# A change to a kernel

A Trainium2 kernel in raw Bass. Each change is traced through the code before it is run; then its result is given, and at the end why.

## The inputs

From the reference program:

~~~python
kernel_name = 'mk_flamingo_gated_d1_seqx_r8_6bb5d5'
~~~

The reference program's inputs, by name, type and shape:

~~~text
x: float32 [64, 128, 128]
ctx_1024: float32 [64, 77, 128]
mask_1x1xSxS2_ik0: int32 [1, 1, 128, 77]
g_xattn: float32 [1]
g_ffn: float32 [1]
L0_xattn_Wq: float32 [8, 8]
L0_xattn_Wk: float32 [8, 8]
L0_xattn_Wv: float32 [8, 8]
L0_xattn_Wo: float32 [128, 128]
L0_xattn_bo: float32 [128]
L0_ffn_shared_w1: float32 [256, 128]
L0_ffn_shared_w2: float32 [128, 256]
L0_ffn_expert_w1: float32 [8, 256, 128]
L0_ffn_expert_w2: float32 [8, 128, 256]
L0_ffn_router_w: float32 [8, 128]
L0_ffn_ln_gamma: float32 [128]
L0_ffn_ln_beta: float32 [128]
~~~

## The kernel

This version passes the check below. Parts that the changes do not touch are left out, as marked.

~~~python
import numpy as np
import concourse.bass as bass
from concourse import mybir
from contextlib import ExitStack
FP32 = mybir.dt.float32
BF16 = mybir.dt.bfloat16
I32 = mybir.dt.int32
FP32R = mybir.dt.float32r
ALU = mybir.AluOpType
ACT = mybir.ActivationFunctionType
AX = mybir.AxisListType
P = 128
B, SQ, D = 64, 128, 128
# ... lines 14 to 16 left out
GH = 4
# ... lines 18 to 20 left out
SP = SK + 1
RN = SP // 6
QB = 4
NQ = B // QB
XC = 8
E, F = 8, 256
FB = F // P
NE = E + 1
EPS = 1e-5
TOKENS = B * SQ
REGION = TOKENS + P
# ... lines 32 to 38 stand in the diff
BANK = 512
def ge(eng, sem, value):
    if not isinstance(value, int) or value > 0:
        eng.wait_ge(sem, value)
def build(nc, A):
    ctx = ExitStack()
    with ctx:
        def sb(name, shape, dt=FP32):
            return ctx.enter_context(nc.sbuf_tensor(name, shape, dt))
# ... lines 48 to 54 stand in the diff
        ones = sb("ones", [P, P])
# ... lines 56 to 70 left out
        WVO = sb("WVO", [P, D])
        gx = sb("gx", [P, 1])
        gf = sb("gf", [P, 1])
# ... lines 74 to 79 stand in the diff
        w2n = sb("w2n", [P, NE, F])
        wabs = sb("wabs", [P, NE, FB])
        half = sb("half", [P, NE, FB])
        nhalf = sb("nhalf", [P, NE, FB])
        wabs2 = sb("wabs2", [P, NE])
        half2 = sb("half2", [P, NE])
        nhalf2 = sb("nhalf2", [P, NE])
        work = sb("work", [P, NE * F])
        neg1 = work[:].rearrange("p (e b d) -> p e b d", e=NE, b=FB)
        W1T = sb("W1T", [P, NE, FB, P], BF16)
        W2T = sb("W2T", [P, NE, FB, P])
        rw = sb("rw", [E, D])
# ... lines 92 to 98 stand in the diff
        ve = sb("ve", [P, B])
        sd = sb("sd", [P, B])
        rstd = sb("rstd", [P, B])
        nmr = sb("nmr", [P, B])
        xn = sb("xn", [P, QB, D])
# ... lines 104 to 111 left out
        prob = sb("prob", [P, 2, 2, 2, GH, SP])
# ... lines 113 to 116 left out
        rrec = sb("rrec", [P, H])
# ... lines 118 to 152 stand in the diff
        cmp_k = sb("cmp_k", [P, E, TOKENS // P])
        cmp_t = sb("cmp_t", [P, NT, E])
        tile_f = sb("tile_f", [P, NT])
        tile_e = sb("tile_e", [P, NT], I32)
# ... lines 157 to 164 stand in the diff
        rest = sb("rest", [P, 2 * P])
# ... lines 166 to 169 left out
        x_in = [sem(f"x_in{c}") for c in range(XC)]
        w_in, ffw_in = sem("w_in"), sem("ffw_in")
        ctx_in = [sem("ctx_in0"), sem("ctx_in1")]
        pool_c, dve_c = sem("pool_step"), sem("dve_step")
# ... lines 174 to 180 stand in the diff
        mt_psum, mt_copied = sem("mt_psum"), sem("mt_copied")
        shifted, exp_done = sem("shifted"), sem("exp_done")
        pt_psum = [sem("pt_psum0"), sem("pt_psum1")]
        pt_copied = [sem("pt_copied0"), sem("pt_copied1")]
        pv_done, o_ready, proj_done, x1_done = sem("pv_done"), sem("o_ready"), sem("proj_done"), sem("x1_done")
        spread_psum, spread_copied = sem("spread_psum"), sem("spread_copied")
        x1_stats, kp_copied, kbd_ready = sem("x1_stats"), sem("kp_copied"), sem("kbd_ready")
# ... lines 188 to 199 stand in the diff
        zs_psum, zr_psum, silu_done, y_psum, y_sum, res_ready = (sem(x) for x in ("zs_psum", "zr_psum", "silu_done", "y_psum", "y_sum", "res_ready"))
        rrec_done = sem("rrec_done")
        out_done = [sem(f"out_done{k}") for k in range(SLOTS)]
        block = ctx.enter_context(nc.Block())
        N_W = 8 + 3
        @block.sync
# ... lines 206 to 212 stand in the diff
                ge(sp, prep_psum, 3 * (q - 2) + 2)
                sp.dma_start(ctxq[:, s], A["ctx"][bass.ds(q * QB, QB)].rearrange("b k d -> k b d")).then_inc(ctx_in[s], 16)
# ... lines 215 to 219 left out
            sp.wait_ge(tables_ready, 1)
# ... lines 221 to 228 stand in the diff
                    if not first:
                        sp.wait_ge(out_done[k], 32 * g)
                    for a in range(2):
                        row = sp.value_load(tile_row[0:1, bass.ds((g * SLOTS + k) * 2 + a, 1)], min_val=0, max_val=E * REGION)
                        sp.dma_start(tin[:, k, a, :], A["rows"][bass.ds(row, P), :]).then_inc(tile_in[k], 16)
# ... lines 234 to 239 left out
        def _(pool):
            n = [0]
            def step(ins):
                n[0] += 1
                ins.then_inc(pool_c, 1)
                pool.wait_ge(pool_c, n[0])
# ... lines 246 to 251 left out
            step(nc.gpsimd.affine_select(out=ident[:], in_=ident[:], compare_op=ALU.not_equal, fill=1.0,
                                         base=0, pattern=[[-1, P]], channel_multiplier=1))
            step(nc.gpsimd.memset(headsel[:], 1.0))
# ... lines 255 to 262 stand in the diff
                step(nc.gpsimd.memset(rank[:, i:i + 1], float(E - i)))
# ... lines 264 to 274 left out
            step(nc.gpsimd.affine_select(out=trib[:], in_=onesb[:], compare_op=ALU.is_ge, fill=0.0, base=-1,
                                         pattern=[[1, P]], channel_multiplier=-1))
            for i in range(NE):
                step(nc.gpsimd.memset(region0[:, i:i + 1], float(i * REGION)))
# ... lines 279 to 284 stand in the diff
            pool.wait_ge(bd_ready, 1)
            def own_columns(v):
                return bass.AP(v.tensor, v.offset, [list(v.ap[0]), [GH * GR, G], [GR + HD, GH], [1, HD]])
            def make_vm(b, j, s):
                ge(pool, pv_done, b - 1)
                nc.gpsimd.tensor_tensor(own_columns(vm[:, j % 2]),
# ... lines 291 to 298 stand in the diff
                    ins = nc.gpsimd.tensor_tensor(
# ... lines 300 to 302 left out
            def add_probs(b, s):
# ... lines 304 to 307 left out
                nc.gpsimd.tensor_tensor(part[:], p[:, :, 0:m], p[:, :, m:SP], ALU.add).then_inc(part_step, 1)
                pool.wait_ge(part_step, 2 * b + 1)
                nc.gpsimd.tensor_tensor(part[:, :, 0:RN], part[:, :, 0:RN], part[:, :, RN:2 * RN], ALU.add).then_inc(part_step, 1)
# ... lines 311 to 329 stand in the diff
                for j in range(QB):
# ... lines 331 to 336 left out
                        expand_keys(b + 1, q, s, j + 1)
# ... lines 338 to 346 stand in the diff
            for i2 in range((NQ - 4) // 2):
                quad(2 * i2 + 3, 1, i2 + 2)
                quad(2 * i2 + 4, 0, i2 + 3)
# ... lines 350 to 376 stand in the diff
                                                     in_=res[:, k, a, :], in_offset=None,
# ... lines 378 to 381 left out
        def _(dve):
            n = [0]
            def step(ins, signal=None):
                if signal is not None:
                    ins.then_inc(signal, 1)
                    dve.wait_ge(signal, 1)
                    return
                n[0] += 1
                ins.then_inc(dve_c, 1)
                dve.wait_ge(dve_c, n[0])
            def newton(v, inv):
# ... lines 393 to 395 left out
                step(nc.vector.tensor_tensor(inv, inv, sd[:], ALU.mult))
# ... lines 397 to 403 stand in the diff
            for bd, w in ((wq_bd, wq8), (wk_bd, wk8), (wv_bd, wv8)):
# ... lines 405 to 421 left out
            dve.wait_ge(wvo_psum, 1)
# ... lines 423 to 428 stand in the diff
            def prep_k(q):
                dve.wait_ge(kp_copied, 2 * q + 1)
                nc.vector.tensor_tensor(kp[1][:], PS[:, 6, 0:QB * SK], kp[0][:], ALU.subtract).then_inc(kp_copied, 1)
# ... lines 432 to 445 left out
            def sums(b, s):
# ... lines 447 to 451 left out
                nc.vector.tensor_copy(rinv[:, s], rrec[:].unsqueeze(2).broadcast_to([P, H, HD])).then_inc(rinv_done, 1)
            def normalise(b):
                dve.wait_ge(pv_done, b + 1)
                dve.wait_ge(spread_copied, b + 1)
# ... lines 456 to 482 stand in the diff
                if front:
                    take_max(b, 0)
                if mid:
                    copy_pt(b - 1, 1 - s, 0)
                if front:
                    take_max(b, 1)
                if mid:
                    copy_pt(b - 1, 1 - s, 1)
                if back:
                    normalise(b - 2)
                if mid:
                    sums(b - 1, 1 - s)
                if prep and j == 0:
# ... lines 496 to 508 stand in the diff
                    at = b if isinstance(b, int) else 2
# ... lines 510 to 514 left out
            for i2 in range((NQ - 4) // 2):
                quad(2 * i2 + 3, 1)
# ... lines 517 to 565 stand in the diff
            step(nc.vector.tensor_reduce(tiles_of[:, 0], cmp_k[:], AX.X, ALU.add))
# ... lines 567 to 579 left out
            step(nc.vector.tensor_reduce(tile_f[:], cmp_t[:], AX.X, ALU.add))
# ... lines 581 to 610 stand in the diff
                ge(dve, tileT_psum, n - 1)
# ... lines 612 to 661 left out
        def _(act):
# ... lines 663 to 679 left out
            nc.scalar.activation(tgf[:], gf[:], ACT.Tanh).then_inc(tanh_ready, 1)
            act.wait_ge(var_ready, 1)
            nc.scalar.activation(sd[:], ve[:], ACT.Sqrt).then_inc(sd_ready, 1)
# ... lines 683 to 701 stand in the diff
                                     bias=beta[:], scale=gamma[:]).then_inc(hT_copied, 1)
# ... lines 703 to 724 left out
            def exps(b, s, u):
# ... lines 726 to 728 left out
                ge(act, part_done, b - 1)
# ... lines 730 to 736 stand in the diff
            prep_ctx(0)
            prep_k(0)
            def quad(q, q2, last=False):
                for j in range(QB):
# ... lines 741 to 757 left out
                    if not last:
# ... lines 759 to 762 left out
                        elif j == 2:
# ... lines 764 to 769 stand in the diff
# ... lines 770 to 773 left out
# ... lines 774 to 808 stand in the diff
                ge(act, split_done, n - 1)
                nc.scalar.activation(hT[:, k % 2], PS[:, 6, 0:2 * P], ACT.Identity,
                                     bias=beta[:], scale=gamma[:]).then_inc(tileT_copied, 1)
# ... lines 812 to 843 left out
        def _(pe):
# ... lines 845 to 916 left out
            def spread_sums(b, s, maxima):
                pe.wait_ge(rinv_done, b + 1)
                ge(pe, mt_copied, maxima)
# ... lines 920 to 931 stand in the diff
                    ins = nc.tensor.transpose(PS[:, 6, j * P:(j + 1) * P], xn[:, j, :], ident[:])
                ins.then_inc(hT_psum, 1)
            def logits():
                for j in range(QB):
                    ins = nc.tensor.matmul(PS[:, 7, LG + j * E:LG + (j + 1) * E],
                                           hq[:, j * P:(j + 1) * P], RWT[:], start=True, stop=True)
                return ins
            for part_ in range(3):
                prep(0, 0, part_, 1)
            def step_of(b, s, j, front, mid, back, q=None, q2=None, arrived=None, prepare=False, preps=0, keys=0,
                        h_of=None, logits_of=None, hs=0):
                if front:
                    scores(b, j, q2, 0)
                if mid:
                    transpose_probs(b - 1, 1 - s, 0)
                if front:
                    scores(b, j, q2, 1)
                    ge(pe, prep_copied, preps)
                    ge(pe, kp_copied, keys)
                    ge(pe, hT_copied, hs)
                if back:
                    spread_sums(b - 2, s, 2 * min(b, B) if isinstance(b, int) else 2 * b)
                if front:
                    transpose_max(b, 0, back)
                if mid:
                    transpose_probs(b - 1, 1 - s, 1)
                if front:
                    shift(b, 0)
                if back:
                    weigh(b - 2, s, (0, 1))
                if front:
                    transpose_max(b, 1, back)
                if back:
                    weigh(b - 2, s, (2, 3))
                if front:
                    shift(b, 1)
                if prepare and j < 3:
                    pe.wait_ge(mt_copied, 2 * b + 2)
                    prep(q + 1, 1 - q2, j, arrived)
                if h_of is not None and j == 3:
# ... lines 972 to 978 stand in the diff
# ... lines 979 to 993 left out
# ... lines 994 to 1019 stand in the diff
# ... lines 1020 to 1085 left out
def kernel(**inputs):
# ... lines 1087 to 1090 left out
    for short, name in NAMES.items():
        a = np.ascontiguousarray(inputs[name])
        arrays[f"in_{short}"] = a
        args[short] = nc.dram_tensor(f"in_{short}", a.shape, mybir.dt.from_np(a.dtype), kind="ExternalInput").ap()
    args["out"] = nc.dram_tensor("out", (B, SQ, D), FP32, kind="ExternalOutput").ap()
    args["rows"] = nc.dram_tensor("rows", (E * REGION + P, ROW), FP32, kind="Internal").ap()
# ... lines 1097 to 1099 left out
~~~

## The check

Each version is built for the chip and then run in the instruction-level simulator with its race detector on. The run must end, and the outputs must be finite and agree with the reference within bounds. A version can fail by a data race, a semaphore race, a deadlock, NaN or inf, wrong values, a read of memory that it has not written, or a refusal by the build. The simulator fills memory that was never written with NaN and refuses most reads of bytes that still belong to an earlier tile. The race detector takes semaphore waits and drains, with what follows from them, as order. Queue order serves between TensorE's matmuls and transposes, except in the row-tile case below; on another engine it does not order a compute instruction's write after an earlier compute instruction's read, whatever the distance. It also counts as data races, when nothing orders them, two engines on one PSUM bank and 32-partition quadrant, reads included; two matmuls from different row tiles of one tiling mode into one bank and quadrant; and two Pool instructions in which different Q7 cores both read or both write the same 16 partitions, the cores being counted from each operand's start partition. A wait on an engine's compute instruction covers its earlier compute instructions. Most reads of SBUF or PSUM bytes last written under another tensor's name are refused, padding included.

## Change 1, to the kernel above

~~~diff
--- before.py
+++ after.py
@@ -32,7 +32,10 @@
 ROW = D + 4
 NT = -(-(TOKENS // P + E - 1) // 12) * 12
 LG = 384
-PAYS = 4
+RK = LG + QB * E
+WPART = 3
+WFIRST = 8
+NEARLY = 4
 SLOTS = 6
 NG = NT // 2 // SLOTS
 MASKED = -1e20
@@ -48,7 +51,7 @@
         def sem(name):
             return ctx.enter_context(nc.semaphore(name))
         PS = ctx.enter_context(nc.psum_tensor("PS", [P, 8, BANK], FP32))
-        X = sb("X", [P, B, D])
+        X = sb("X", [P, B, ROW])
         ctxq = sb("ctxq", [SK, 2, QB, D])
         ident = sb("ident", [P, P])
         identb = sb("identb", [P, P], BF16)
@@ -74,6 +77,10 @@
         tgx = sb("tgx", [P, 1])
         tgf = sb("tgf", [P, 1])
         bo = sb("bo", [P, D])
+        bo_part = sb("bo_part", [P, 3, D], BF16)
+        bo_rest = sb("bo_rest", [P, D])
+        bo3 = sb("bo3", [P, D], BF16)
+        ones3 = sb("ones3", [P, P], BF16)
         gamma = sb("gamma", [P, 1])
         beta = sb("beta", [P, 1])
         w1n = sb("w1n", [P, NE, FB, D])
@@ -92,7 +99,6 @@
         carrier = sb("carrier", [P, 1])
         dve_carrier = sb("dve_carrier", [P, 1])
         act_carrier = sb("act_carrier", [P, 1])
-        spare = sb("spare", [P, QB])
         RWT = sb("RWT", [P, E])
         st = sb("st", [P, B, 6])
         mv = sb("mv", [P, B, 2])
@@ -118,35 +124,32 @@
         rinv = sb("rinv", [P, 2, H, HD])
         rspread = sb("rspread", [P, P])
         oT = sb("oT", [P, P])
-        lg = sb("lg", [P, B, E])
-        lmax = sb("lmax", [P, B])
-        eq = sb("eq", [P, B, E])
+        lg = sb("lg", [P, QB, E])
+        lmax = sb("lmax", [P, QB])
+        eq = sb("eq", [P, QB, E])
         rank = sb("rank", [P, E])
-        best = sb("best", [P, B])
-        gate = sb("gate", [P, B, E])
-        topp = sb("topp", [P, B])
+        best = sb("best", [P, QB])
+        gate = sb("gate", [P, QB, E])
+        gsum = sb("gsum", [P, QB])
+        place = sb("place", [P, QB, E])
+        before = sb("before", [P, QB + 1, E])
         hq = sb("hq", [P, BANK])
         stq = sb("stq", [P, QB, 6])
         mvq = sb("mvq", [P, QB, 2])
         veq = sb("veq", [P, QB])
         invq = sb("invq", [P, QB])
-        rsq = sb("rsq", [P, QB])
-        nmq = sb("nmq", [P, QB])
         mhalf = sb("mhalf", [P, QB])
-        threehalf = sb("threehalf", [P, QB])
-        minus = sb("minus", [P, QB])
         sdq = sb("sdq", [P, QB])
         trib = sb("trib", [P, P], BF16)
         onesb = sb("onesb", [P, P], BF16)
-        eqb = sb("eqb", [P, B, E], BF16)
+        eqb = sb("eqb", [P, QB, E], BF16)
         region0 = sb("region0", [P, NE])
         num = sb("num", [P, NT])
         num_i = sb("num_i", [P, NT], I32)
         tok_i = sb("tok_i", [P, B], I32)
-        scan = sb("scan", [P, 2, B // 2, E])
-        free_row = sb("free_row", [P, 3, E])
+        free_row = sb("free_row", [P, E])
         counts = sb("counts", [P, E])
-        pos = sb("pos", [P, B])
+        pos = sb("pos", [P, QB])
         pos_i = sb("pos_i", [P, B], I32)
         tiles_of = sb("tiles_of", [P, 3, E])
         gap = sb("gap", [P, E])
@@ -157,8 +160,6 @@
         tile_row = sb("tile_row", [P, NT], I32)
         pad_row_i = sb("pad_row_i", [P, NE], I32)
         padding = sb("padding", [P, ROW])
-        pay = prob[:].rearrange("p a b c d e -> p (a b c d e)")[:, 0:PAYS * QB * ROW].rearrange("p (s b r) -> p s b r", s=PAYS, b=QB)
-        pay_i = sb("pay_i", [P, PAYS, QB], I32)
         tin = sb("tin", [P, SLOTS, 2, ROW])
         xh = sb("xh", [P, 2, 2, D])
         hT = sb("hT", [P, 2, 2 * P])
@@ -174,7 +175,7 @@
         consts_ready, var_ready, sd_ready, stats_ready = (sem(x) for x in ("consts_ready", "var_ready", "sd_ready", "stats_ready"))
         tanh_ready, bd_ready, wo_psum, wo_copied = (sem(x) for x in ("tanh_ready", "bd_ready", "wo_psum", "wo_copied"))
         wvo_psum, quantised, wT_psum, wT_copied = (sem(x) for x in ("wvo_psum", "quantised", "wT_psum", "wT_copied"))
-        xb_ready, top_ready, gexp_ready = (sem(x) for x in ("xb_ready", "top_ready", "gexp_ready"))
+        bo_ready, l_ready, gexp_ready = (sem(x) for x in ("bo_ready", "l_ready", "gexp_ready"))
         xn_ready, vm_ready = sem("xn_ready"), sem("vm_ready")
         prep_psum, prep_copied = sem("prep_psum"), sem("prep_copied")
         scores_ready, max_ready = sem("scores_ready"), sem("max_ready")
@@ -188,12 +189,10 @@
         mx_done, hi_done, part_step, part_done = sem("mx_done"), sem("hi_done"), sem("part_step"), sem("part_done")
         rsum_done, rinv_done, xhi_done = (sem(x) for x in ("rsum_done", "rinv_done", "xhi_done"))
         h_ready, hT_psum, hT_copied, logits_done = sem("h_ready"), sem("hT_psum"), sem("hT_copied"), sem("logits_done")
-        norm_step, logits_kept = sem("norm_step"), sem("logits_kept")
-        root_step = sem("root_step")
+        var_done, inv_done, root_done = sem("var_done"), sem("inv_done"), sem("root_done")
         eq_ready, ranks_psum, pos_ready, tables_ready = (sem(x) for x in ("eq_ready", "ranks_psum", "pos_ready", "tables_ready"))
-        pay_ready = sem("pay_ready")
         rw_psum, rw_copied = sem("rw_psum"), sem("rw_copied")
-        sorted_out = [sem(f"sorted_out{k}") for k in range(PAYS)]
+        sorted_out = sem("sorted_out")
         pads_out, carried, act_carried = sem("pads_out"), sem("carried"), sem("act_carried")
         tile_in = [sem(f"tile_in{k}") for k in range(SLOTS)]
         xh_ready, tileT_psum, tileT_copied, h_part, split_done = (sem(x) for x in ("xh_ready", "tileT_psum", "tileT_copied", "h_part", "split_done"))
@@ -206,7 +205,7 @@
         def _(sp):
             for c in range(XC):
                 n = B // XC
-                sp.dma_start(X[:, c * n:(c + 1) * n, :],
+                sp.dma_start(X[:, c * n:(c + 1) * n, 0:D],
                              A["x"][c * n:(c + 1) * n].rearrange("b q d -> q b d")).then_inc(x_in[c], 16)
             def load_ctx(q, s):
                 ge(sp, vm_ready, QB * (q - 1))
@@ -221,8 +220,7 @@
             for e in range(NE):
                 row = sp.value_load(pad_row_i[0:1, e:e + 1], min_val=0, max_val=E * REGION)
                 sp.dma_start(A["rows"][bass.ds(row, P), :], padding[:]).then_inc(pads_out, 16)
-            for k in range(PAYS):
-                sp.wait_ge(sorted_out[k], 16 * B // PAYS)
+            sp.wait_ge(sorted_out, 16 * B)
             sp.wait_ge(pads_out, 16 * NE)
             def group(g, first=False):
                 for k in range(SLOTS):
@@ -255,8 +253,7 @@
             band(headsel[:], [[-HD, H], [0, HD]], 0, HD - 1, 1)
             step(nc.gpsimd.memset(vm[:], 0.0))
             step(nc.gpsimd.memset(ones[:], 1.0))
-            for t, value in ((mhalf, -0.5), (threehalf, 1.5), (minus, -1.0)):
-                step(nc.gpsimd.memset(t[:], value))
+            step(nc.gpsimd.memset(mhalf[:], -0.5))
             step(nc.gpsimd.memset(nm[:], 0.0))
             step(nc.gpsimd.memset(prob[:], 0.0))
             for i in range(E):
@@ -279,6 +276,10 @@
             step(nc.gpsimd.iota(num_i[:], pattern=[[1, NT]], base=0, channel_multiplier=0))
             step(nc.gpsimd.tensor_copy(num[:], num_i[:]))
             step(nc.gpsimd.iota(tok_i[:], pattern=[[SQ, B]], base=0, channel_multiplier=1))
+            step(nc.gpsimd.tensor_copy(X[:, :, D + 3:ROW].bitcast(I32), tok_i[:].unsqueeze(2)))
+            step(nc.gpsimd.memset(ones3[:], 1.0))
+            step(nc.gpsimd.affine_select(out=ones3[:], in_=ones3[:], compare_op=ALU.is_ge, fill=0.0, base=2,
+                                         pattern=[[0, P]], channel_multiplier=-1))
             step(nc.gpsimd.memset(padding[:], 0.0))
             step(nc.gpsimd.memset(padding[:, ROW - 1:ROW].bitcast(I32), TOKENS))
             pool.sem_inc(consts_ready, 1)
@@ -291,8 +292,6 @@
                                         ctxq[:, s, j, :].rearrange("k (g i c) -> k g i c", g=G, i=GH),
                                         ones[0:SK, 0:P].rearrange("k (g i c) -> k g i c", g=G, i=GH),
                                         ALU.mult).then_inc(vm_ready, 1)
-                xb = X[:, bass.ds(b, 1), :].squeeze(1)
-                nc.gpsimd.tensor_tensor(xb, xb, bo[:], ALU.add).then_inc(xb_ready, 1)
             def expand_keys(b, q, s, j):
                 pool.wait_ge(kp_copied, 2 * (q + 1))
                 for w in range(2):
@@ -311,19 +310,15 @@
                 pool.wait_ge(part_step, 2 * b + 2)
                 nc.gpsimd.tensor_tensor(part[:, :, 0:RN], part[:, :, 0:RN], part[:, :, 2 * RN:3 * RN], ALU.add).then_inc(part_done, 1)
             def root(q):
-                ge(pool, root_step, 11 * q)
-                ge(pool, h_ready, q)
-                pool.wait_ge(norm_step, 3 * q + 3)
-                for k, (to, in0, in1, op) in enumerate((
-                        (invq, veq, mhalf, ALU.pow), (sdq, invq, invq, ALU.mult), (sdq, sdq, veq, ALU.mult),
-                        (sdq, sdq, mhalf, ALU.mult), (sdq, sdq, threehalf, ALU.add), (rsq, invq, sdq, ALU.mult),
-                        (nmq, mvq, rsq, ALU.mult), (nmq, nmq, minus, ALU.mult))):
-                    nc.gpsimd.tensor_tensor(to[:], in0[:, :, 0] if in0 is mvq else in0[:], in1[:], op).then_inc(root_step, 1)
-                    pool.wait_ge(root_step, 11 * q + k + 1)
-            def keep_root(q):
-                quad_ = slice(q * QB, (q + 1) * QB) if isinstance(q, int) else bass.ds(q * QB, QB)
-                nc.gpsimd.tensor_copy(rstd[:, quad_], rsq[:]).then_inc(root_step, 1)
-                nc.gpsimd.tensor_copy(nmr[:, quad_], nmq[:]).then_inc(root_step, 1)
+                pool.wait_ge(var_done, q + 1)
+                ge(pool, root_done, q)
+                nc.gpsimd.tensor_tensor(invq[:], veq[:], mhalf[:], ALU.pow).then_inc(inv_done, 1)
+            def row_of(idx):
+                return bass.IndirectOffsetOnAxis(ap=idx.bitcast(mybir.dt.uint32), axis=0)
+            def send_rows(b):
+                pool.wait_ge(pos_ready, b // QB + 1)
+                nc.gpsimd.indirect_dma_start(out=A["rows"][:, :], out_offset=row_of(pos_i[:, b:b + 1]),
+                                             in_=X[:, b, :], in_offset=None).then_inc(sorted_out, 16)
             def quad(q, s, arrived, last=False):
                 pool.wait_ge(xn_ready, q + 1)
                 pool.wait_ge(ctx_in[s], 16 * arrived)
@@ -338,9 +333,8 @@
                     elif not last:
                         expand_keys(b + 1, q + 1, 1 - s, 0)
                     make_vm(b, j, s)
-                    if j == 2 and not (isinstance(q, int) and q == 0):
-                        nc.gpsimd.tensor_tensor(spare[:], mhalf[:], mhalf[:], ALU.add).then_inc(root_step, 1)
-                        keep_root(q - 1)
+                    if b >= 3 * QB - 1:
+                        send_rows(b - (3 * QB - 1))
             expand_keys(0, 0, 0, 0)
             for q in range(3):
                 quad(q, q % 2, q // 2 + 1)
@@ -350,27 +344,16 @@
             quad(NQ - 1, 1, NQ // 2, last=True)
             add_probs(B - 1, 1)
             root(NQ - 1)
-            nc.gpsimd.tensor_tensor(spare[:], mhalf[:], mhalf[:], ALU.add).then_inc(root_step, 1)
-            keep_root(NQ - 1)
+            for b in range(B - (3 * QB - 1), B):
+                send_rows(b)
             def carry(n):
                 pool.wait_ge(carried, n + 1)
                 nc.gpsimd.tensor_tensor(carrier[:], rank[:, 0:1], rank[:, 0:1], ALU.add).then_inc(carried, 1)
             nc.gpsimd.memset(carrier[:], 0.0).then_inc(carried, 1)
-            def row_of(idx):
-                return bass.IndirectOffsetOnAxis(ap=idx.bitcast(mybir.dt.uint32), axis=0)
-            def sort_quad(q, s):
-                pool.wait_ge(pay_ready, q + 1)
-                carry(q)
-                for j in range(QB):
-                    nc.gpsimd.indirect_dma_start(out=A["rows"][:, :], out_offset=row_of(pay_i[:, s, j:j + 1]),
-                                                 in_=pay[:, s, j, :], in_offset=None).then_inc(sorted_out[s], 16)
-            with pool.Fori(0, NQ // PAYS) as i4:
-                for s in range(PAYS):
-                    sort_quad(PAYS * i4 + s, s)
             def group(g):
                 for k in range(SLOTS):
                     pool.wait_ge(res_ready, g * SLOTS + k + 1)
-                    carry(NQ + g * SLOTS + k)
+                    carry(g * SLOTS + k)
                     for a in range(2):
                         nc.gpsimd.indirect_dma_start(out=A["out"].rearrange("b q d -> (b q) d"),
                                                      out_offset=row_of(tin[:, k, a, ROW - 1:ROW]),
@@ -397,7 +380,7 @@
             for b in range(B):
                 if b % (B // XC) == 0:
                     dve.wait_ge(x_in[b // (B // XC)], 16)
-                ins = nc.vector.bn_stats(st[:, b, :], X[:, b, :])
+                ins = nc.vector.bn_stats(st[:, b, :], X[:, b, 0:D])
             step(ins)
             dve.wait_ge(w_in, 16 * N_W)
             dve.wait_ge(consts_ready, 1)
@@ -423,6 +406,17 @@
             step(nc.vector.tensor_scalar(WVO[:], PS[:, 0, 0:D], tgx[:], None, ALU.mult))
             dve.wait_ge(rw_psum, 1)
             step(nc.vector.tensor_copy(RWT[:], PS[:, 4, 0:E]), rw_copied)
+            def split_bias():
+                step(nc.vector.tensor_copy(free_row[:], region0[:, 0:E]))
+                step(nc.vector.tensor_copy(bo_part[:, 0], bo[:]))
+                step(nc.vector.tensor_tensor(bo_rest[:], bo[:], bo_part[:, 0], ALU.subtract))
+                step(nc.vector.tensor_copy(bo_part[:, 1], bo_rest[:]))
+                step(nc.vector.tensor_tensor(bo_rest[:], bo_rest[:], bo_part[:, 1], ALU.subtract))
+                step(nc.vector.tensor_copy(bo_part[:, 2], bo_rest[:]))
+                step(nc.vector.tensor_scalar(bo3[:], bo_part[:, 0], ident[:, 0:1], None, ALU.mult))
+                step(nc.vector.scalar_tensor_tensor(bo3[:], bo_part[:, 1], ident[:, 1:2], bo3[:], ALU.mult, ALU.add))
+                step(nc.vector.scalar_tensor_tensor(bo3[:], bo_part[:, 2], ident[:, 2:3], bo3[:], ALU.mult, ALU.add),
+                     bo_ready)
             def prep_x(q, qs):
                 dve.wait_ge(xhi_done, q + 1)
                 nc.vector.tensor_tensor(xT[1][:, qs], PS[:, 6, :], xT[0][:, qs].bitcast(FP32), ALU.subtract).then_inc(prep_copied, 1)
@@ -456,27 +450,88 @@
                 nc.vector.tensor_tensor(oT[:], PS[:, 7, 0:P], rspread[:], ALU.mult).then_inc(o_ready, 1)
             def residual(b, j):
                 dve.wait_ge(proj_done, b + 1)
-                dve.wait_ge(xb_ready, b + 1)
-                xb = X[:, bass.ds(b, 1), :].squeeze(1)
+                xb = X[:, b, 0:D]
                 nc.vector.tensor_tensor(xb, xb, PS[:, 7, 2 * P:3 * P], ALU.add).then_inc(x1_done, 1)
                 dve.wait_ge(x1_done, b + 1)
                 nc.vector.bn_stats(st[:, bass.ds(b, 1), :].squeeze(1), xb).then_inc(x1_stats, 1)
-            def then(ins, count):
-                ins.then_inc(norm_step, 1)
-                dve.wait_ge(norm_step, count)
             def statistics(q):
-                quad_ = slice(q * QB, (q + 1) * QB) if isinstance(q, int) else bass.ds(q * QB, QB)
                 dve.wait_ge(x1_stats, QB * (q + 1))
-                nc.vector.tensor_scalar(stq[:], st[:, quad_, :], 1.0, None, ALU.mult).then_inc(norm_step, 1)
-                dve.wait_ge(norm_step, 3 * q + 1)
-                nc.vector.tensor_scalar(dve_carrier[:], stq[:, 0, 0:1], 1.0, None, ALU.mult)
                 for j in range(QB):
-                    ins = nc.vector.bn_aggr(mvq[:, j, :], stq[:, j, :])
-                then(ins, 3 * q + 2)
-                then(nc.vector.tensor_scalar(veq[:], mvq[:, :, 1], 1.0 + EPS, EPS * EPS, ALU.mult, ALU.add), 3 * q + 3)
-            def keep_logits(q):
-                quad_ = slice(q * QB, (q + 1) * QB) if isinstance(q, int) else bass.ds(q * QB, QB)
-                nc.vector.tensor_copy(lg[:, quad_, :], PS[:, 7, LG:LG + QB * E].rearrange("p (b e) -> p b e", e=E)).then_inc(logits_kept, 1)
+                    ins = nc.vector.bn_aggr(mvq[:, j, :], st[:, q * QB + j, :])
+                step(ins)
+                ge(dve, inv_done, q)
+                nc.vector.tensor_scalar(veq[:], mvq[:, :, 1], 1.0 + EPS, EPS * EPS, ALU.mult, ALU.add).then_inc(var_done, 1)
+            def refine(q):
+                quad_ = slice(q * QB, (q + 1) * QB)
+                rs, nm_ = X[:, quad_, D], X[:, quad_, D + 1]
+                dve.wait_ge(inv_done, q + 1)
+                step(nc.vector.tensor_tensor(sdq[:], invq[:], invq[:], ALU.mult))
+                step(nc.vector.tensor_tensor(sdq[:], sdq[:], veq[:], ALU.mult))
+                step(nc.vector.tensor_scalar(sdq[:], sdq[:], -0.5, 1.5, ALU.mult, ALU.add))
+                step(nc.vector.tensor_tensor(rs, invq[:], sdq[:], ALU.mult))
+                nc.vector.scalar_tensor_tensor(nm_, mvq[:, :, 0], -1.0, rs, ALU.mult, ALU.mult).then_inc(root_done, 1)
+            def shape_of(t):
+                return t.unsqueeze(2).broadcast_to([P, QB, E])
+            def keep_logits(r):
+                ge(dve, gexp_ready, r)
+                step(nc.vector.tensor_copy(lg[:], PS[:, 7, LG:LG + QB * E].rearrange("p (b e) -> p b e", e=E)))
+            def below_top(r):
+                step(nc.vector.tensor_reduce(lmax[:], lg[:], AX.X, ALU.max))
+                nc.vector.tensor_tensor(lg[:], lg[:], shape_of(lmax[:]), ALU.subtract).then_inc(l_ready, 1)
+                dve.wait_ge(l_ready, r + 1)
+            def choose(r):
+                step(nc.vector.tensor_scalar(eq[:], lg[:], 0.0, None, ALU.is_equal))
+                step(nc.vector.tensor_tensor(eq[:], eq[:], rank[:].unsqueeze(1).broadcast_to([P, QB, E]), ALU.mult))
+                step(nc.vector.tensor_reduce(best[:], eq[:], AX.X, ALU.max))
+                nc.vector.tensor_tensor(eqb[:], eq[:], shape_of(best[:]), ALU.is_equal).then_inc(eq_ready, 1)
+            def keep_ranks(r):
+                step(nc.vector.tensor_copy(before[:], PS[:, 7, RK:RK + (QB + 1) * E].rearrange("p (b e) -> p b e", e=E)))
+            def place_rows(r):
+                quad_ = slice(r * QB, (r + 1) * QB)
+                step(nc.vector.tensor_tensor(place[:], before[:, 0:QB], free_row[:].unsqueeze(1).broadcast_to([P, QB, E]), ALU.add))
+                nc.vector.tensor_tensor(free_row[:], free_row[:], before[:, QB], ALU.add)
+                step(nc.vector.tensor_tensor(place[:], place[:], eqb[:], ALU.mult))
+                step(nc.vector.tensor_reduce(pos[:], place[:], AX.X, ALU.add))
+                nc.vector.tensor_copy(pos_i[:, quad_], pos[:])
+                dve.wait_ge(gexp_ready, r + 1)
+                step(nc.vector.tensor_reduce(gsum[:], gate[:], AX.X, ALU.add))
+                nc.vector.reciprocal(X[:, quad_, D + 2], gsum[:]).then_inc(pos_ready, 1)
+            w1p = [w1n[:, i:i + WPART] for i in range(0, NE, WPART)]
+            w2p = [w2n[:, i:i + WPART] for i in range(0, NE, WPART)]
+            def quantise(i, k):
+                r_ = slice(i * WPART, (i + 1) * WPART)
+                w1, w2 = w1p[i], w2p[i]
+                neg = work[:, 0:WPART * F].rearrange("p (e b d) -> p e b d", e=WPART, b=FB)
+                neg2 = work[:, 0:WPART * F].rearrange("p (e f) -> p e f", e=WPART)
+                if k == 0:
+                    if i == 0:
+                        dve.wait_ge(ffw_in, 16 * 4)
+                    step(nc.vector.tensor_reduce(wabs[:, r_], w1, AX.X, ALU.add, apply_absolute_value=True))
+                if k == 1:
+                    step(nc.vector.tensor_reduce(wabs2[:, r_], w2, AX.X, ALU.add, apply_absolute_value=True))
+                if k == 2:
+                    step(nc.vector.tensor_scalar(wabs[:, r_], wabs[:, r_], 1.0 / D, 1e-5, ALU.mult, ALU.max))
+                    step(nc.vector.tensor_scalar(wabs2[:, r_], wabs2[:, r_], 1.0 / F, 1e-5, ALU.mult, ALU.max))
+                    nc.vector.tensor_scalar(half[:, r_], wabs[:, r_], 0.5, None, ALU.mult)
+                    nc.vector.tensor_scalar(nhalf[:, r_], wabs[:, r_], -0.5, None, ALU.mult)
+                    nc.vector.tensor_scalar(half2[:, r_], wabs2[:, r_], 0.5, None, ALU.mult)
+                    step(nc.vector.tensor_scalar(nhalf2[:, r_], wabs2[:, r_], -0.5, None, ALU.mult))
+                    step(nc.vector.tensor_scalar(wabs2[:, r_], wabs2[:, r_], tgf[:], None, ALU.mult))
+                if k == 3:
+                    step(nc.vector.tensor_tensor(neg, w1, nhalf[:, r_].unsqueeze(3).broadcast_to(list(w1.shape)), ALU.is_lt))
+                if k == 4:
+                    step(nc.vector.tensor_tensor(w1, w1, half[:, r_].unsqueeze(3).broadcast_to(list(w1.shape)), ALU.is_gt))
+                if k == 5:
+                    step(nc.vector.tensor_tensor(w1, w1, neg, ALU.subtract))
+                if k == 6:
+                    step(nc.vector.tensor_tensor(neg2, w2, nhalf2[:, r_].unsqueeze(2).broadcast_to(list(w2.shape)), ALU.is_lt))
+                if k == 7:
+                    step(nc.vector.tensor_tensor(w2, w2, half2[:, r_].unsqueeze(2).broadcast_to(list(w2.shape)), ALU.is_gt))
+                if k == 8:
+                    step(nc.vector.tensor_tensor(w2, w2, neg2, ALU.subtract))
+                if k == 9:
+                    nc.vector.tensor_tensor(w2, w2, wabs2[:, r_].unsqueeze(2).broadcast_to(list(w2.shape)),
+                                            ALU.mult).then_inc(quantised, 1)
             prep_x(0, 0)
             prep_k(0)
             def step_of(b, s, j, front, mid, back, q=None, q2=None, prep=False, stats_of=None, logits_of=None):
@@ -496,13 +551,28 @@
                     prep_x(q + 1, 1 - q2)
                 if prep and j == 2:
                     prep_k(q + 1)
-                if back and j == 0 and logits_of is not None:
+                if j == 0 and logits_of is not None:
                     dve.wait_ge(proj_done, b - 1)
                     keep_logits(logits_of)
+                if j == 2 and logits_of is not None:
+                    dve.wait_ge(proj_done, b - 1)
+                    keep_ranks(logits_of)
                 if back:
                     residual(b - 2, (j + 2) % QB)
+                if j == 0 and logits_of is not None:
+                    below_top(logits_of)
                 if j == 1 and stats_of is not None:
                     statistics(stats_of)
+                if j == 1 and logits_of is not None:
+                    choose(logits_of)
+                if j == 2 and stats_of is not None:
+                    refine(stats_of)
+                if j == 3 and logits_of is not None:
+                    place_rows(logits_of)
+                if b == 0:
+                    split_bias()
+                if WFIRST <= b < WFIRST + 30:
+                    quantise((b - WFIRST) // 10, (b - WFIRST) % 10)
             def quad(q, q2, last=False):
                 for j in range(QB):
                     b = q * QB + j
@@ -517,49 +587,20 @@
                 quad(2 * i2 + 4, 0)
             quad(NQ - 1, 1, last=True)
             step_of(B, 0, 0, False, True, True, logits_of=NQ - 2)
-            step_of(B + 1, 1, 1, False, False, True, stats_of=NQ - 1)
-            def route(part_):
-                lo = part_ * B // 2
-                half_ = slice(lo, lo + B // 2)
-                shape = [P, B // 2, E]
-                l, q_ = lg[:, half_], eq[:, half_]
-                step(nc.vector.tensor_reduce(lmax[:, half_], l, AX.X, ALU.max))
-                step(nc.vector.tensor_tensor(l, l, lmax[:, half_].unsqueeze(2).broadcast_to(shape), ALU.subtract))
-                step(nc.vector.tensor_scalar(q_, l, 0.0, None, ALU.is_equal))
-                step(nc.vector.tensor_tensor(q_, q_, rank[:].unsqueeze(1).broadcast_to(shape), ALU.mult))
-                step(nc.vector.tensor_reduce(best[:, half_], q_, AX.X, ALU.max))
-                nc.vector.tensor_tensor(q_, q_, best[:, half_].unsqueeze(2).broadcast_to(shape), ALU.is_equal).then_inc(top_ready, 1)
-                dve.wait_ge(top_ready, part_ + 1)
-                nc.vector.tensor_copy(eqb[:, half_], q_).then_inc(eq_ready, 1)
-                dve.wait_ge(ranks_psum, part_ + 1)
-                cum = PS[:, 2 * part_, 0:B // 2 * E].rearrange("p (b e) -> p b e", e=E)
-                tot = PS[:, 2 * part_ + 1, 0:B // 2 * E].rearrange("p (b e) -> p b e", e=E)
-                step(nc.vector.tensor_copy(scan[:, 0], tot))
-                c, shift_by = 0, 1
-                while shift_by < B // 2:
-                    nc.vector.tensor_copy(scan[:, 1 - c, 0:shift_by], scan[:, c, 0:shift_by])
-                    step(nc.vector.tensor_tensor(scan[:, 1 - c, shift_by:], scan[:, c, shift_by:],
-                                                 scan[:, c, 0:B // 2 - shift_by], ALU.add))
-                    c, shift_by = 1 - c, 2 * shift_by
-                w = scan[:, 1 - c]
-                step(nc.vector.tensor_tensor(w, scan[:, c], tot, ALU.subtract))
-                step(nc.vector.tensor_tensor(w, w, cum, ALU.add))
-                step(nc.vector.tensor_tensor(w, w, free_row[:, part_].unsqueeze(1).broadcast_to(shape), ALU.add))
-                step(nc.vector.tensor_tensor(w, w, q_, ALU.mult))
-                nc.vector.tensor_tensor(free_row[:, part_ + 1], free_row[:, part_], scan[:, c, B // 2 - 1, :], ALU.add)
-                step(nc.vector.tensor_reduce(pos[:, half_], w, AX.X, ALU.add))
-                step(nc.vector.tensor_copy(pos_i[:, half_], pos[:, half_]))
-                dve.wait_ge(gexp_ready, part_ + 1)
-                step(nc.vector.tensor_reduce(topp[:, half_], gate[:, half_], AX.X, ALU.add))
-                nc.vector.reciprocal(topp[:, half_], topp[:, half_]).then_inc(pos_ready, 1)
-                dve.wait_ge(pos_ready, part_ + 1)
-            step(nc.vector.tensor_copy(free_row[:, 0], region0[:, 0:E]))
-            route(0)
-            dve.wait_ge(logits_done, NQ)
+            step_of(B + 1, 1, 1, False, False, True, stats_of=NQ - 1, logits_of=NQ - 2)
+            refine(NQ - 1)
+            dve.wait_ge(ranks_psum, 1)
+            keep_ranks(NQ - 2)
+            place_rows(NQ - 2)
+            dve.wait_ge(logits_done, 1)
             keep_logits(NQ - 1)
-            dve.wait_ge(logits_kept, NQ)
-            route(1)
-            step(nc.vector.tensor_tensor(counts[:], free_row[:, 2], region0[:, 0:E], ALU.subtract))
+            below_top(NQ - 1)
+            choose(NQ - 1)
+            dve.wait_ge(ranks_psum, 2)
+            keep_ranks(NQ - 1)
+            place_rows(NQ - 1)
+            dve.wait_ge(pos_ready, NQ)
+            step(nc.vector.tensor_tensor(counts[:], free_row[:], region0[:, 0:E], ALU.subtract))
             step(nc.vector.tensor_scalar(tile_f[:], num[:], float(P), None, ALU.mult))
             step(nc.vector.tensor_tensor(cmp_k[:], counts[:].unsqueeze(2).broadcast_to([P, E, TOKENS // P]),
                                          tile_f[:, 0:TOKENS // P].unsqueeze(1).broadcast_to([P, E, TOKENS // P]), ALU.is_gt))
@@ -581,30 +622,7 @@
             step(nc.vector.scalar_tensor_tensor(tile_f[:], num[:], float(P), tile_f[:], ALU.mult, ALU.add))
             step(nc.vector.tensor_scalar(tile_row[:], tile_f[:], float(E * REGION), None, ALU.min))
             nc.vector.tensor_copy(pad_row_i[:, E:NE], region0[:, E:NE])
-            step(nc.vector.tensor_copy(pad_row_i[:, 0:E], free_row[:, 2]), tables_ready)
-            dve.wait_ge(ffw_in, 16 * 4)
-            step(nc.vector.tensor_reduce(wabs[:], w1n[:], AX.X, ALU.add, apply_absolute_value=True))
-            step(nc.vector.tensor_reduce(wabs2[:], w2n[:], AX.X, ALU.add, apply_absolute_value=True))
-            step(nc.vector.tensor_scalar(wabs[:], wabs[:], 1.0 / D, 1e-5, ALU.mult, ALU.max))
-            step(nc.vector.tensor_scalar(wabs2[:], wabs2[:], 1.0 / F, 1e-5, ALU.mult, ALU.max))
-            for s, hh, nh in ((wabs, half, nhalf), (wabs2, half2, nhalf2)):
-                step(nc.vector.tensor_scalar(hh[:], s[:], 0.5, None, ALU.mult))
-                step(nc.vector.tensor_scalar(nh[:], s[:], -0.5, None, ALU.mult))
-            step(nc.vector.tensor_scalar(wabs2[:], wabs2[:], tgf[:], None, ALU.mult))
-            def quantise(w, s, hh, nh, neg, signal=None):
-                shape = list(w.shape)
-                step(nc.vector.tensor_tensor(neg, w, nh.broadcast_to(shape), ALU.is_lt))
-                step(nc.vector.tensor_tensor(w, w, hh.broadcast_to(shape), ALU.is_gt))
-                step(nc.vector.tensor_tensor(w, w, neg, ALU.subtract))
-                if s is not None:
-                    step(nc.vector.tensor_tensor(w, w, s.broadcast_to(shape), ALU.mult), signal)
-            quantise(w1n[:], None, half[:].unsqueeze(3), nhalf[:].unsqueeze(3), neg1)
-            quantise(w2n[:], wabs2[:].unsqueeze(2), half2[:].unsqueeze(2), nhalf2[:].unsqueeze(2),
-                     neg1.rearrange("p e b d -> p e (b d)"), quantised)
-            for e in range(NE):
-                dve.wait_ge(wT_psum, e + 1)
-                nc.vector.tensor_copy(W1T[:, e], PS[:, 2 * (e % 2), 0:F])
-                nc.vector.tensor_copy(W2T[:, e], PS[:, 2 * (e % 2) + 1, 0:F]).then_inc(wT_copied, 1)
+            step(nc.vector.tensor_copy(pad_row_i[:, 0:E], free_row[:]), tables_ready)
             def normalise_tile(g, k):
                 n = g * SLOTS + k
                 dve.wait_ge(tile_in[k], 32 * (g + 1))
@@ -683,19 +701,24 @@
             def make_xn(q):
                 for j in range(QB):
                     b = q * QB + j
-                    ins = nc.scalar.activation(xn[:, j, :], X[:, bass.ds(b, 1), :].squeeze(1), ACT.Identity,
-                                               bias=nmr[:, bass.ds(b, 1)], scale=rstd[:, bass.ds(b, 1)])
+                    ins = nc.scalar.activation(xn[:, j, :], X[:, b, 0:D], ACT.Identity,
+                                               bias=nmr[:, b:b + 1], scale=rstd[:, b:b + 1])
                 ins.then_inc(xn_ready, 1)
             def make_h(q):
-                act.wait_ge(root_step, 11 * q + 8)
+                act.wait_ge(root_done, q + 1)
                 for j in range(QB):
                     b = q * QB + j
-                    if j == 0:
-                        act.wait_ge(act_carried, q + 1)
-                        nc.scalar.copy(act_carrier[:], gx[:]).then_inc(act_carried, 1)
-                    ins = nc.scalar.activation(xn[:, j, :], X[:, bass.ds(b, 1), :].squeeze(1), ACT.Identity,
-                                               bias=nmq[:, j:j + 1], scale=rsq[:, j:j + 1])
+                    ins = nc.scalar.activation(xn[:, j, :], X[:, b, 0:D], ACT.Identity,
+                                               bias=X[:, b, D + 1:D + 2], scale=X[:, b, D:D + 1])
                 ins.then_inc(h_ready, 1)
+            def exp_logits(r):
+                act.wait_ge(l_ready, r + 1)
+                ge(act, pos_ready, r)
+                nc.scalar.activation(gate[:], lg[:], ACT.Exp).then_inc(gexp_ready, 1)
+            def copy_expert(e):
+                act.wait_ge(wT_psum, e + 1)
+                nc.scalar.copy(W1T[:, e], PS[:, 2 * (e % 2), 0:F])
+                nc.scalar.copy(W2T[:, e], PS[:, 2 * (e % 2) + 1, 0:F]).then_inc(wT_copied, 1)
             def copy_h(q):
                 act.wait_ge(hT_psum, q + 1)
                 nc.scalar.activation(hq[:], PS[:, 6, :], ACT.Identity,
@@ -730,7 +753,6 @@
                 nc.scalar.activation(prob[:, s, u, :, :, 0:SK],
                                      PS[:, 2 * u:2 * u + 2, 0:GK].rearrange("p g (i k) -> p g i k", k=SK), ACT.Exp,
                                      scale=float(1.0 / np.sqrt(HD))).then_inc(exp_done, 1)
-            nc.scalar.copy(act_carrier[:], gx[:]).then_inc(act_carried, 1)
             act.wait_ge(stats_ready, 1)
             make_xn(0)
             prep_x(0, 0)
@@ -764,6 +786,8 @@
                             prep_k(q + 1)
                     if j == 3 and not (isinstance(q, int) and q == 0):
                         copy_h(q - 1)
+                    if j == 2 and q >= 2:
+                        exp_logits(q - 2)
             for q in range(3):
                 quad(q, q % 2)
             for i2 in range((NQ - 4) // 2):
@@ -774,35 +798,14 @@
             copy_spread(B - 2)
             copy_pt(B - 1, 1, 1)
             copy_spread(B - 1)
+            for e in range(NEARLY):
+                copy_expert(e)
             make_h(NQ - 1)
+            exp_logits(NQ - 2)
             copy_h(NQ - 1)
-            def fill_pay(q, s):
-                quad_ = slice(q * QB, (q + 1) * QB) if isinstance(q, int) else bass.ds(q * QB, QB)
-                nc.scalar.copy(pay[:, s, :, 0:D], X[:, quad_, :])
-                for col, t in ((0, rstd), (1, nmr), (2, topp)):
-                    nc.scalar.copy(pay[:, s, :, D + col:D + col + 1], t[:, quad_].unsqueeze(2))
-                nc.scalar.copy(pay[:, s, :, D + 3:ROW].bitcast(I32), tok_i[:, quad_].unsqueeze(2))
-                nc.scalar.copy(pay_i[:, s], pos_i[:, quad_]).then_inc(pay_ready, 1)
-            def exp_logits(part_):
-                half_ = slice(part_ * B // 2, (part_ + 1) * B // 2)
-                act.wait_ge(top_ready, part_ + 1)
-                nc.scalar.activation(gate[:, half_], lg[:, half_], ACT.Exp).then_inc(gexp_ready, 1)
-            exp_logits(0)
-            act.wait_ge(pos_ready, 1)
-            act.wait_ge(root_step, 11 * NQ)
-            for s in range(PAYS):
-                fill_pay(s, s)
-            exp_logits(1)
-            for s in range(PAYS):
-                act.wait_ge(sorted_out[s], 16 * QB)
-                fill_pay(PAYS + s, s)
-            act.wait_ge(pos_ready, 2)
-            with act.Fori(0, NQ // PAYS - 2) as i4:
-                for s in range(PAYS):
-                    act.wait_ge(sorted_out[s], 16 * QB * (i4 + 2))
-                    act.wait_ge(act_carried, NQ + PAYS * i4 + s + 1)
-                    nc.scalar.copy(act_carrier[:], gx[:]).then_inc(act_carried, 1)
-                    fill_pay(PAYS * (i4 + 2) + s, s)
+            exp_logits(NQ - 1)
+            for e in range(NEARLY, NE):
+                copy_expert(e)
             def copy_tileT(g, k):
                 n = g * SLOTS + k
                 act.wait_ge(tileT_psum, n + 1)
@@ -920,12 +923,36 @@
                 ge(pe, spread_copied, b)
                 nc.tensor.matmul(PS[:, 6, P:2 * P], rinv[:, s].rearrange("p h d -> p (h d)"), ident[:],
                                  start=True, stop=True).then_inc(spread_psum, 1)
-            def project(b, logits_of=None):
+            def project(b, logits_of=None, ranks_of=None):
                 pe.wait_ge(o_ready, b + 1)
-                ins = nc.tensor.matmul(PS[:, 7, 2 * P:2 * P + D], oT[:], WVO[:], start=True, stop=True)
+                if b == 0:
+                    pe.wait_ge(bo_ready, 1)
+                nc.tensor.matmul(PS[:, 7, 2 * P:2 * P + D], oT[:], WVO[:], start=True, stop=False)
+                ins = nc.tensor.matmul(PS[:, 7, 2 * P:2 * P + D], ones3[:], bo3[:], start=False, stop=True)
                 if logits_of is not None:
+                    ge(pe, l_ready, logits_of)
                     ins = logits()
+                if ranks_of is not None:
+                    ins = count_ranks(ranks_of)
                 ins.then_inc(proj_done, 1)
+            def count_ranks(r):
+                pe.wait_ge(eq_ready, r + 1)
+                ge(pe, pos_ready, r)
+                of = eqb[:].rearrange("p b e -> p (b e)")
+                for n in range(QB):
+                    nc.tensor.matmul(PS[:, 7, RK + (n + 1) * E:RK + (QB + 1) * E], onesb[:], of[:, 0:(QB - n) * E],
+                                     start=n == 0, stop=False, skip_group_check=True)
+                return nc.tensor.matmul(PS[:, 7, RK:RK + QB * E], trib[:], of, start=False, stop=True,
+                                        skip_group_check=True)
+            def transpose_expert(e):
+                pe.wait_ge(quantised, e // WPART + 1)
+                ge(pe, wT_copied, e - 1)
+                for f in range(FB):
+                    nc.tensor.transpose(PS[:, 2 * (e % 2), f * P:(f + 1) * P], w1n[:, e, f, :], ident[:])
+                for f in range(FB):
+                    ins = nc.tensor.transpose(PS[:, 2 * (e % 2) + 1, f * P:(f + 1) * P],
+                                              w2n[:, e, f * P:(f + 1) * P], ident[:])
+                ins.then_inc(wT_psum, 1)
             def transpose_h(q):
                 pe.wait_ge(h_ready, q + 1)
                 for j in range(QB):
@@ -972,7 +999,7 @@
                     pe.wait_ge(mt_copied, 2 * b + 2)
                     transpose_h(h_of)
                 if back:
-                    project(b - 2, logits_of if j == 0 else None)
+                    project(b - 2, logits_of if j == 0 else None, logits_of if j == 2 else None)
             def quad(q, q2, arrived=None, last=False):
                 for j in range(QB):
                     b = q * QB + j
@@ -994,26 +1021,18 @@
             pe.wait_ge(hT_copied, NQ - 1)
             step_of(B, 0, 0, False, True, True, logits_of=NQ - 2)
             step_of(B + 1, 1, 1, False, False, True)
+            pe.wait_ge(x1_done, B)
+            count_ranks(NQ - 2).then_inc(ranks_psum, 1)
+            for e in range(NEARLY):
+                transpose_expert(e)
             pe.wait_ge(spread_copied, B)
             transpose_h(NQ - 1)
             pe.wait_ge(hT_copied, NQ)
-            pe.wait_ge(x1_done, B)
-            logits().then_inc(logits_done, NQ)
-            for part_ in range(2):
-                half_ = eqb[:, part_ * B // 2:(part_ + 1) * B // 2].rearrange("p b e -> p (b e)")
-                pe.wait_ge(eq_ready, part_ + 1)
-                nc.tensor.matmul(PS[:, 2 * part_, 0:B // 2 * E], trib[:], half_, start=True, stop=True)
-                nc.tensor.matmul(PS[:, 2 * part_ + 1, 0:B // 2 * E], onesb[:], half_, start=True, stop=True).then_inc(ranks_psum, 1)
-            pe.wait_ge(quantised, 1)
-            for e in range(NE):
-                if e >= 2:
-                    pe.wait_ge(wT_copied, e - 1)
-                for f in range(FB):
-                    nc.tensor.transpose(PS[:, 2 * (e % 2), f * P:(f + 1) * P], w1n[:, e, f, :], ident[:])
-                for f in range(FB):
-                    ins = nc.tensor.transpose(PS[:, 2 * (e % 2) + 1, f * P:(f + 1) * P],
-                                              w2n[:, e, f * P:(f + 1) * P], ident[:])
-                ins.then_inc(wT_psum, 1)
+            pe.wait_ge(pos_ready, NQ - 1)
+            logits().then_inc(logits_done, 1)
+            count_ranks(NQ - 1).then_inc(ranks_psum, 1)
+            for e in range(NEARLY, NE):
+                transpose_expert(e)
             def load_experts(first_tile, n):
                 return nc.values_load_multi_w_load_instructions(
                     tile_e[0:1, bass.ds(first_tile, n)], engines=[mybir.EngineType.PE], min_val=0, max_val=E - 1,
~~~

### Trace

1. The hunks in order.
- Constants: PAYS goes; RK = 416, WPART, WFIRST, NEARLY arrive.
- Buffers: X rows grow to ROW = 132. bo_part, bo_rest, bo3, ones3, gsum, place, before are new. lg, eq, gate, eqb, pos shrink to one quad; pay and scan go.
- Semaphores: bo_ready, l_ready, var_done, inv_done, root_done are new; sorted_out becomes one.
- SP: X loads go to 0:D, and one wait on 16*B replaces four.
- Pool: the token column and ones3 are set up, root keeps only the pow, and send_rows replaces sort_quad.
- DVE: split_bias, refine, per-quad routing and sliced quantise move into the steps.
- ACT: make_h reads X columns D and D+1; exp_logits runs per quad; copy_expert is new.
- PE: project adds a bias matmul, count_ranks uses bank 7 columns 416:456, and transpose_expert is split 4 + 5.

2. Space. X grows by 64*4*4 = 1024 bytes. The bias buffers add 768 + 512 + 256 + 256 = 1792. lg, eq and gate each fall from 2048 to 128, and scan's 4096 goes. The net is a decrease.

3. Bias. Does `ones3.T @ bo3` give bo on every row? `base=2, channel_multiplier=-1` keeps partitions 0 to 2. bo3 receives part k times column k of ident, so row k holds part k. Three bf16 parts recover nearly all of fp32. Every in-place bo3 write has a step wait before it. bo was added directly to X[q, d], so it is already broadcast. The second matmul has start=False right after the start=True one over the same 128 columns, so it adds. project(0) waits on bo_ready, signalled at the end of DVE step 0, while project(0) is issued in step 2.

4. Rank sums. n=0 starts and writes blocks 1..4 with of 0..3; n=1 adds of 0..2 into blocks 2..4; n=3 adds of 0 into block 4. Block m therefore holds the totals of quad members before m. trib then adds to blocks 0..3. Is block 0 stale? The n=0 start clears the bits of the whole 2 KiB bank, so block 0 is overwritten, as the Trainium skill's PSUM page states for first_mm. That clear hits finished groups in bank 7, whose data stays. The columns end at 416 + 40 = 456, below 512.

5. Bank 7 between PE and DVE. At j=0 project(b-2) ends with logits, and proj_done sits on the last instruction. DVE waits proj_done b-1 before keep_logits, then runs residual. The same holds for keep_ranks at j=2. Both copies precede the residual that raises x1_done, so any later PE write ordered by x1_done covers them. The wait inside weigh is in left-out lines. In the tail count_ranks(14) waits x1_done 64; logits of quad 15 wait pos_ready 15, after keep_ranks(14); count_ranks(15) waits eq_ready 16, after keep_logits(15).

6. Routing buffers. keep_logits(r) waits gexp_ready r, so lg is free of ACT. exp_logits(r) waits pos_ready r, so gate is free of DVE. In the loop, eqb is rewritten by choose(r+1), after keep_ranks(r) waited on PE's proj_done and place_rows(r) stepped past its read. free_row is updated without its own wait, but the earlier read was stepped and the next step covers the update. With first r=0: logits in quad 2 j=0, ranks at j=2, positions at j=3. free_row starts from region0 in split_bias.

7. Normalisation. statistics(q) writes veq after inv_done q, so Pool has read the old one. Pool rewrites invq after root_done q. refine waits inv_done q+1, steps sdq three ops and rs, and root_done follows nm_. The mvq rewrite in the next quad follows many waited DVE instructions. The formula invq*(1.5-0.5*v*invq²) equals the removed one.

8. Could make_h now deadlock? It waits root_done q+1, raised at the end of DVE step j=2, while the removed version needed only Pool after j=1. If ACT ran make_h ahead of a copy that DVE's j=2 step needs, a cycle would form. The place of make_h in the ACT quad is left out. PE consumes h at j=3, so a place after the j=2 copies works; no printed line shows a cycle.

9. Sending rows. Pool at b=11 sends row 0 and waits pos_ready 1, raised in DVE step 11. Step 11 of DVE needs Pool's make_vm and add_probs up to that step; make_vm precedes send_rows in print, add_probs's call is left out. At b=63 it sends 52 and waits pos_ready 14, which is place_rows(13) in step 63. The last 11 rows follow root(15); pos_ready 16 needs refine(15), which needs that root, issued earlier. No cycle. The reciprocal carries pos_ready and covers the pos_i copy and X's columns; later DVE writes touch other quads. sorted_out is waited only at its total, 16*64 = 1024.

10. Column 131: Pool writes it in setup, D+2 comes from place_rows, D and D+1 from refine, 0:D from the load and residual. All 132 columns are written before the DMA. Token numbers stay below 2^24.

11. Quantise. b = 8..37 gives (b-8)//10 = 0, 1, 2, ten slices each. work is read in k=5 and k=8 under step before being rewritten. k=9 raises quantised to 3 in all; expert 3 needs 2, expert 8 needs 3. Where the ffw_in loads are issued is left out; if they followed the ctx loads on SP, DVE at b=8 would stall. Nothing printed says so. tgf rests on a tanh_ready wait, also left out.

12. Experts. Banks 0..3 are reused after x1_done 64, which follows all probabilities and maxima. Expert 2 waits wT_copied 1. The ACT order is experts 0..3, make_h, exp 14, copy_h, exp 15, experts 4..8. PE order is ranks 14, experts 0..3, transpose_h, logits and ranks 15, experts 4..8. Expert 3's transposes need wT_copied 2 and quantised 2. place_rows(14) needs exp 14, after make_h, after refine(15), which DVE issues earlier. No cycle.

13. Carriers. Pool's first memset raises carried to 1, and carry(0) waits for 1, so the new offset agrees. act_carried loses its printed users. logits_done becomes 1, and its only printed wait is for 1.

14. Weighing. No printed fault was found. The riskiest new access is the bank 7 rank sum beside DVE reads, closed by proj_done, x1_done and pos_ready. What remains is a deadlock through the unseen place of make_h or of the ffw_in loads. The forecast is a pass.

Verdict before the run: it passes the check (chance of passing: 73 in 100).

### Result

The version passed the check. It also gave the right result on a Trainium2 chip.

## Why change 1 passed

A near version failed with a data race:

~~~text
PsumBankConflict: PSUM bank conflict (core 0): DVE READ(PS) and the earlier PE WRITE(PS) both use PSUM bank 7, partitions 0-31, and nothing orders them: the earlier instruction is PE instruction #4006 and engine DVE is only synchronized with PE instructions through #4005.
Prior Instruction I-14280 :  PE Matmult out=[dt.float32@PS_set+4040:[[4096, 128], [1, 8]]] in=[dt.bfloat16@eqb_set:[[32, 128], [1, 8]], dt.bfloat16@onesb_set:[[128, 128], [1, 128]]] start_tensor_calc=False stop_tensor_calc=True tile_size=(128, 128) tile_position=(0, 0) 
[cut]
~~~

From that version to this one:

~~~diff
--- before.py
+++ after.py
@@ -486,5 +486,4 @@
                 nc.vector.tensor_tensor(eqb[:], eq[:], shape_of(best[:]), ALU.is_equal).then_inc(eq_ready, 1)
             def keep_ranks(r):
-                dve.wait_ge(ranks_psum, r + 1)
                 step(nc.vector.tensor_copy(before[:], PS[:, 7, RK:RK + (QB + 1) * E].rearrange("p (b e) -> p b e", e=E)))
             def place_rows(r):
@@ -591,4 +590,5 @@
             step_of(B + 1, 1, 1, False, False, True, stats_of=NQ - 1, logits_of=NQ - 2)
             refine(NQ - 1)
+            dve.wait_ge(ranks_psum, 1)
             keep_ranks(NQ - 2)
             place_rows(NQ - 2)
@@ -597,4 +597,5 @@
             below_top(NQ - 1)
             choose(NQ - 1)
+            dve.wait_ge(ranks_psum, 2)
             keep_ranks(NQ - 1)
             place_rows(NQ - 1)
@@ -942,8 +943,6 @@
                     nc.tensor.matmul(PS[:, 7, RK + (n + 1) * E:RK + (QB + 1) * E], onesb[:], of[:, 0:(QB - n) * E],
                                      start=n == 0, stop=False, skip_group_check=True)
-                nc.tensor.matmul(PS[:, 7, RK:RK + QB * E], trib[:], of, start=False, stop=True,
-                                 skip_group_check=True).then_inc(ranks_psum, 1)
-                return nc.tensor.matmul(PS[:, 7, RK + (QB + 1) * E:RK + (QB + 2) * E], onesb[:], of[:, 0:E],
-                                        start=False, stop=True, skip_group_check=True)
+                return nc.tensor.matmul(PS[:, 7, RK:RK + QB * E], trib[:], of, start=False, stop=True,
+                                        skip_group_check=True)
             def transpose_expert(e):
                 pe.wait_ge(quantised, e // WPART + 1)
@@ -1024,5 +1023,5 @@
             step_of(B + 1, 1, 1, False, False, True)
             pe.wait_ge(x1_done, B)
-            count_ranks(NQ - 2)
+            count_ranks(NQ - 2).then_inc(ranks_psum, 1)
             for e in range(NEARLY):
                 transpose_expert(e)
@@ -1032,5 +1031,5 @@
             pe.wait_ge(pos_ready, NQ - 1)
             logits().then_inc(logits_done, 1)
-            count_ranks(NQ - 1)
+            count_ranks(NQ - 1).then_inc(ranks_psum, 1)
             for e in range(NEARLY, NE):
                 transpose_expert(e)
~~~

The easiest break is `keep_ranks` reading bank 7 while PE is still writing rank sums. In the near version the increment of `ranks_psum` sat on the `trib` matmul, and one more matmul followed into `RK + (QB + 1) * E`. That is column 456 of bank 7, or 7*512 + 456 = 4040, the offset in the message; 8 columns, `eqb` and `onesb` also match. DVE was synchronised only through #4005, while #4006 wrote the bank.

Inside the steps `dve.wait_ge(proj_done, b - 1)` already covered the last matmul, because `ins.then_inc(proj_done, 1)` follows `count_ranks`. The failing read was therefore likely one of the two tail calls, which had only `ranks_psum`; the message does not say which.

The passing version drops the trailing matmul. The returned `trib` matmul is now the last of the count, and `count_ranks(NQ - 2).then_inc(ranks_psum, 1)` and its `NQ - 1` twin signal from it. DVE meets them with waits for 1 and 2.

The deciding rule is the checker's stated one: two engines on one PSUM bank and quadrant need an order, even at disjoint columns (456 and up against 416 to 455). The PSUM page says the same of the chip.

The trace in hindsight. The forecast was right. Step 5 carried it for the in-loop reads with `proj_done`, but the tail reads were never closed.

Step 14 is false: "closed by proj_done, x1_done and pos_ready". The tail reads `keep_ranks(NQ - 2)` and `keep_ranks(NQ - 1)` are ordered after the PE writes by `ranks_psum` 1 and 2, which the trace never names.

Step 2 is false: "scan's 4096 goes". The size is 2*32*8*4 = 2048 bytes; the net is still a decrease.

Steps 5, 8, 9 and 11 leaned on left-out lines: the wait in `weigh`, the place of `make_h`, the `add_probs` call, and the `ffw_in` loads and tgf wait. The pass settles the deadlock doubts of 8, 9 and 11.

To carry over. When a change packs several matmuls into a PSUM bank that another engine reads, check for every call site, loop and tail, that the reader's waits cover the last matmul into that bank that is not held until after the read, even if that matmul writes columns that are not read.
